# A change to a kernel

A Trainium2 kernel in raw Bass. Each change is traced through the code before it is run; then its result is given, and at the end why.

## The inputs

From the reference program:

~~~python
kernel_name = 'mk_seq_postln_d1_jaxref_r4_91b065'
~~~

The reference program's inputs, by name, type and shape:

~~~text
L0_attn_hidden_states: float32 [8, 1024, 256]
L0_attn_Wq: float32 [256, 256]
L0_attn_bq: float32 [256]
L0_attn_Wk: float32 [256, 256]
L0_attn_bk: float32 [256]
L0_attn_Wv: float32 [256, 256]
L0_attn_bv: float32 [256]
L0_attn_Wo: float32 [256, 256]
L0_attn_bo: float32 [256]
L0_ffn_ln1_g: float32 [256]
L0_ffn_ln1_b: float32 [256]
L0_ffn_w1: float32 [1024, 256]
L0_ffn_b1: float32 [1024]
L0_ffn_ln2_g: float32 [1024]
L0_ffn_ln2_b: float32 [1024]
L0_ffn_w2: float32 [256, 1024]
L0_ffn_b2: float32 [256]
~~~

## The kernel

This version passes the check below. Parts that the changes do not touch are left out, as marked.

~~~python
from contextlib import ExitStack
import concourse.bass as bass
from concourse import mybir
F32 = mybir.dt.float32
F32R = mybir.dt.float32r
ALU = mybir.AluOpType
ACT = mybir.ActivationFunctionType
AX = mybir.AxisListType
P = 128
ATTN_EPS = 1e-6
LN_EPS = 1e-5
SCALE_FLOOR = 1e-5
class Uses:
    def __init__(self, first, bank, banks):
        self.first, self.bank, self.banks, self.k = first, bank, banks, 0
    def take(self):
        k = self.k
        self.k += 1
        return self.first + k, (self.bank + k) % self.banks
class Half:
    def __init__(self, n, lap=0):
        self.n, self.lap, self.par = n, lap, n % 2
    def at(self, per_half, k=0):
        return per_half * self.n + k + 2 * per_half * self.lap
    def ahead(self, d):
        return Half(self.n + d, self.lap)
def block_kernel(nc, x, Wq, bq, Wk, bk, Wv, bv, Wo, bo, ln1_g, ln1_b, w1, b1, ln2_g, ln2_b, w2, b2, out):
    B, S, E = x.shape
    HID = w1.shape[0]
    HEADS = 16
    HD = E // HEADS
    TOK = 512
    NH = B * S // TOK
    NT = TOK // P
    EC = E // P
    HC = HID // P
    HB = P // HD
    AW = P + HB
    VW = P + 4
    assert S == 2 * TOK and EC == 2 and HC == 8 and NT == 4 and NH % 2 == 0 and NH >= 6
    T_PRO, M_PRO, F_PRO = 17, 2 * NT, 2 * EC
    T_AT, M_AT, F_AT = [T_PRO], [M_PRO], [F_PRO]
# ... lines 43 to 47 left out
    T_PER, M_PER, F_PER = T_AT[3] - T_AT[2], M_AT[3] - M_AT[2], F_AT[3] - F_AT[2]
    assert (2 * T_PER) % 3 == 0 and M_PER % 2 == 0 and F_PER % 2 == 0
    def t_uses(h):
        return Uses(T_AT[h.n] + 2 * T_PER * h.lap, T_AT[h.n] % 3, 3)
    def m_uses(h):
        return Uses(M_AT[h.n] + 2 * M_PER * h.lap, M_AT[h.n] % 2, 2)
    def f_uses(h):
        return Uses(F_AT[h.n] + 2 * F_PER * h.lap, F_AT[h.n] % 2, 2)
    def after(eng, sem, count):
        if not isinstance(count, int) or count > 0:
            eng.wait_ge(sem, count)
    x_v = x.rearrange("b s e -> (b s) e").rearrange("(n p t) e -> p n t e", p=P, t=NT)
    out_v = out.rearrange("b s e -> (b s) e").rearrange("(n p t) e -> p n t e", p=P, t=NT)
    with ExitStack() as ctx:
        def sb(name, shape, dt=F32):
            return ctx.enter_context(nc.sbuf_tensor(name, shape, dt))
        def sem(name):
            return ctx.enter_context(nc.semaphore(name))
        T = [ctx.enter_context(nc.psum_tensor(f"T{i}", [P, 512], F32)) for i in range(3)]
        M = [ctx.enter_context(nc.psum_tensor(f"M{i}", [P, 512], F32)) for i in range(2)]
        F = [ctx.enter_context(nc.psum_tensor(f"F{i}", [P, 512], F32)) for i in range(2)]
        state = ctx.enter_context(nc.psum_tensor("state", [P, 512], F32))
# ... lines 70 to 82 left out
        VEC = {"bq": (0, EC), "g1": (EC, EC), "c1": (2 * EC, EC), "b1": (3 * EC, HC),
               "g2": (3 * EC + HC, HC), "c2": (3 * EC + 2 * HC, HC)}
        NV = 3 * EC + 3 * HC
# ... lines 86 to 109 left out
        x_in = sb("x_in", [P, 2, NT, E])
        xt_hi = sb("xt_hi", [P, EC, TOK], F32R)
        xt_lo = sb("xt_lo", [P, EC, TOK], F32R)
        q_t = sb("q_t", [P, 2, EC, TOK])
# ... lines 114 to 182 left out
        attn_step = sem("attn_step")
        a_hi_made = sem("a_hi_made")
        x_bo_made = sem("x_bo_made")
        ln1_step = sem("ln1_step")
# ... lines 187 to 203 left out
        def vcol(name, k):
            return vec[:, VEC[name][0] + k:VEC[name][0] + k + 1]
        def f32(ap):
            return ap.bitcast(F32)
        def load_vectors(eng, vectors):
            for name, v in vectors:
                at, n = VEC[name]
                eng.dma_start(vec_rows[at:at + n, :], v.rearrange("(c p) -> c p", p=P)).then_inc(vec_loaded, 16)
# ... lines 212 to 214 left out
            def load_x(h):
                sp.dma_start(x_in[:, h.par], x_v[:, h.at(1)]).then_inc(x_loaded[h.par], 16)
            def load_w(i, w):
                sp.dma_start(w_raw[i][:, 0:EC, :], w.rearrange("(c p) e -> p c e", p=P)).then_inc(w_loaded[i], 16)
# ... lines 219 to 236 left out
            def half(h):
                if h.n + 4 < NH:
                    sp.wait_ge(t_filled, T_AT[h.n] + 2 * T_PER * h.lap)
                    sp.wait_ge(x_bo_made, h.at(1, 3))
                    load_x(h.ahead(4))
                if h.n >= 2:
                    store(h.ahead(-2))
            def store(h):
                sp.wait_ge(out_made, h.at(NT, NT))
                sp.dma_start(out_v[:, h.at(1)], y2[:, h.par]).then_inc(out_free[h.par], 16)
# ... lines 247 to 263 left out
        def _(pool):
# ... lines 265 to 280 left out
            def rows_plus_bo(h):
                pool.wait_ge(x_loaded[h.par], 16 * (h.n // 2 + 1) + 16 * h.lap)
                pool.tensor_tensor(x_bo[:, h.par], x_in[:, h.par], bo_all[:, None, :].to_broadcast([P, NT, E]),
                                   ALU.add).then_inc(x_bo_made, 1)
            pool.wait_ge(rows_loaded, 64)
            rows_plus_bo(Half(0))
            rows_plus_bo(Half(1))
            def carry_wait():
                pool.tensor_tensor(pool_unused[:], minus_ones[:, 0:1], minus_ones[:, 0:1], ALU.mult)
            def power2(h):
                pool.wait_ge(ln2_step, h.at(NT + 2, NT + 2))
                pool.tensor_tensor(r2[:], var2[:], minus_half[:], ALU.pow).then_inc(r2_made, 1)
                pool.wait_ge(r2_made, h.at(3, 1))
                pool.tensor_tensor(r2_step[:], r2[:], step[:, 1:2].to_broadcast([P, NT]), ALU.mult).then_inc(r2_made, 1)
                pool.wait_ge(r2_made, h.at(3, 2))
                pool.tensor_tensor(shift2[:], minus_mean2[:], r2_step[:], ALU.mult).then_inc(r2_made, 1)
            def take_mean2(h):
                for t in range(NT + 1):
                    if t < NT:
                        pool.wait_ge(r2_made, h.at(3, 3))
                        if t >= 2:
                            pool.wait_ge(x1_c_made, h.at(NT, t - 1))
                        pool.tensor_tensor(mean_rows[:, t % 2], c_all[:], shift2[:, t:t + 1].to_broadcast([P, E]),
                                           ALU.mult).then_inc(mean_rows_made, 1)
                    if t >= 1:
                        pool.wait_ge(mean_rows_made, h.at(NT, t))
                        pool.tensor_tensor(x1_e[:, h.par, t - 1], x1_e[:, h.par, t - 1], mean_rows[:, (t - 1) % 2],
                                           ALU.add).then_inc(x1_c_made, 1)
            def power3(h):
                pool.wait_ge(ln3_step, h.at(2 * NT + 1, 2 * NT + 1))
                after(pool, out_made, h.at(NT))
                pool.tensor_tensor(r3[:], var3[:], minus_half[:], ALU.pow).then_inc(r3_made, 1)
                pool.wait_ge(r3_made, h.at(3, 1))
                pool.tensor_tensor(mean_r3[:], mv3[:, :, 0], r3[:], ALU.mult).then_inc(r3_made, 1)
                pool.wait_ge(r3_made, h.at(3, 2))
                pool.tensor_tensor(shift3[:], mean_r3[:], minus_ones[:], ALU.mult).then_inc(r3_made, 1)
            def make_out(h):
                pool.wait_ge(r3_made, h.at(3, 3))
                for t in range(NT):
                    if t == 0:
                        carry_wait()
                    pool.tensor_scalar(y2[:, h.par, t], y2[:, h.par, t], r3[:, t:t + 1], shift3[:, t:t + 1],
                                       ALU.mult, ALU.add).then_inc(out_made, 1)
            def power1(h):
                pool.wait_ge(ln1_step, h.at(2 * NT + 2, 2 * NT + 2))
                pool.tensor_tensor(r1[:, 1], var1[:, 1], minus_half[:], ALU.pow).then_inc(r1_made, 1)
                pool.tensor_tensor(r1[:, 0], var1[:, 0], minus_half[:], ALU.pow).then_inc(r1_made, 1)
                pool.wait_ge(r1_made, h.at(4, 2))
                pool.tensor_tensor(mean_r1[:], mv1[:, :, 0], r1[:, 0], ALU.mult).then_inc(r1_made, 1)
                pool.wait_ge(r1_made, h.at(4, 3))
                pool.tensor_tensor(shift1[:], mean_r1[:], minus_ones[:], ALU.mult).then_inc(r1_made, 1)
            def first_rows(h):
                for t in range(NT):
                    pool.tensor_scalar(x1_e[:, h.par, t], y1[:, t], r1[:, 0, t:t + 1], shift1[:, t:t + 1],
                                       ALU.mult, ALU.add).then_inc(x1_made, 1)
                if h.n == 0:
                    pool.wait_ge(consts_made, 2)
                pool.wait_ge(x1_made, h.at(NT, NT))
                pool.tensor_tensor(x1_e[:, h.par], x1_e[:, h.par], e_all[:, None, :].to_broadcast([P, NT, E]),
                                   ALU.add).then_inc(x1_e_made, 1)
            def half(h):
                power1(h)
                pool.wait_ge(r1_made, h.at(4, 4))
                if h.n >= 1:
                    power2(h.ahead(-1))
                    pool.wait_ge(x1_e_made, h.at(1, 0))
                    take_mean2(h.ahead(-1))
                rows_plus_bo(h.ahead(2))
                if h.n >= 2:
                    power3(h.ahead(-2))
                first_rows(h)
                if h.n >= 2:
                    make_out(h.ahead(-2))
            half(Half(0))
            half(Half(1))
            with pool.Fori(0, LAPS) as lap:
                half(Half(2, lap))
                half(Half(3, lap))
            for n in PEELED:
                half(Half(n))
            a, b = Half(NH - 2), Half(NH - 1)
            pool.wait_ge(x1_e_made, a.n)
            power2(a.ahead(-1))
            take_mean2(a.ahead(-1))
            power1(a)
            pool.wait_ge(r1_made, a.at(4, 4))
            first_rows(a)
            power3(a.ahead(-2))
            make_out(a.ahead(-2))
            power1(b)
            pool.wait_ge(r1_made, b.at(4, 4))
            first_rows(b)
            power2(a)
            take_mean2(a)
            power3(b.ahead(-2))
            make_out(b.ahead(-2))
            pool.wait_ge(x1_e_made, NH)
            power2(b)
            take_mean2(b)
            power3(a)
            power3(b)
        @block.tensor
        def _(pe):
            def turn(tu, tiles):
                u, bank = tu.take()
                after(pe, t_drained, u - 2)
                for at, src in tiles:
                    mm = pe.transpose(T[bank][:, at * P:at * P + P], src, ident[:])
                mm.then_inc(t_filled, 1)
            def turn_x(h, tu):
                pe.wait_ge(x_loaded[h.par], 16 * (h.n // 2 + 1) + 16 * h.lap)
                for c in range(EC):
                    turn(tu, [(t, x_in[:, h.par, t, c * P:c * P + P]) for t in range(NT)])
            def project_q(h, c, fu):
                _, bank = fu.take()
                if h.n >= 3:
                    pe.wait_ge(gelu_made, h.ahead(-3).at(HC, HC - EC + c + 1))
                elif h.n >= 1:
                    pe.wait_ge(q_made, (h.n - 1) * EC + c + 1)
                k = 0
                for ec in range(EC):
                    for w, xt in ((wq_hi, xt_hi), (wq_hi, xt_lo), (wq_lo, xt_hi)):
                        mm = pe.matmul(F[bank][:], w[:, ec, c * P:c * P + P], xt[:, ec],
                                       start=(k == 0), stop=(k == 3 * EC - 1))
                        k += 1
                mm.then_inc(f_filled, 1)
            def project_kv(t, mu):
                u, bank = mu.take()
                after(pe, m_drained, u - 1)
                k = 0
                for ec in range(EC):
                    for xt, w in ((xt_hi, wkv_hi), (xt_lo, wkv_hi), (xt_hi, wkv_lo)):
                        pe.matmul(M[bank][:], xt[:, ec, t * P:t * P + P], w[:, ec], start=(k == 0), stop=False)
                        k += 1
                pe.matmul(M[bank][:, 0:E], ones_r[:], bk_parts[:], start=False, stop=True).then_inc(m_filled, 1)
            def sum_state(h, kv_drained):
                if h.par == 0 and h.n >= 2:
                    pe.wait_ge(kv_made, (h.n // 2) * 2 * EC + 2 * EC * h.lap)
                pe.wait_ge(m_drained, kv_drained)
                for t in range(NT):
                    for c in range(EC):
                        first = h.par == 0 and t == 0
                        last = h.par == 1 and t == NT - 1
                        mm = pe.matmul(state[:, c * AW:c * AW + P + 1], k_sb[:, t, c * P:c * P + P],
                                       v_sb[:, t, c, 0:P + 1], start=first and c == 0, stop=last,
                                       skip_group_check=True)
                if h.par == 1:
                    mm.then_inc(state_summed, 1)
            def attend(h, t, tu):
                if t == 0:
                    pe.wait_ge(kv_made, (h.n // 2 + 1) * 2 * EC + 2 * EC * h.lap)
                    pe.wait_ge(q_made, h.at(EC, EC))
                u, bank = tu.take()
                pe.wait_ge(t_drained, u - 2)
                for c in range(EC):
                    mm = pe.matmul(T[bank][:, c * AW:c * AW + AW], q_t[:, h.par, c, t * P:t * P + P],
                                   kv[:, c], start=True, stop=True)
                mm.then_inc(t_filled, 1)
            def project_o(t, mu, at_hi=at_hi, at_lo=at_lo):
                u, bank = mu.take()
                pe.wait_ge(m_drained, u - 1)
                k = 0
                for ec in range(EC):
                    for a, w in ((at_hi, wo_hi), (at_lo, wo_hi), (at_hi, wo_lo)):
                        mm = pe.matmul(M[bank][:, 0:E], a[:, ec, t * P:t * P + P], w[:, ec],
                                       start=(k == 0), stop=(k == 3 * EC - 1))
                        k += 1
                mm.then_inc(m_filled, 1)
            def turn_gelu(h, part, t, tu):
                pe.wait_ge(gelu_made, h.at(HC, part * 4 + 4))
                turn(tu, [(i, g[:, part * 4 + i, t * P:t * P + P]) for i in range(4)])
            def feed_1(h, j, fu):
                _, bank = fu.take()
                if j >= EC:
                    pe.wait_ge(gelu_made, h.at(HC, j - 1))
                elif h.n < NH - 2:
                    pe.wait_ge(q_made, h.ahead(2).at(EC, j + 1))
                else:
                    pe.wait_ge(gelu_made, h.ahead(-1).at(HC, HC - EC + j + 1))
                k = 0
                for ec in range(EC):
                    for part in (ht_hi, ht_lo):
                        mm = pe.matmul(F[bank][:], w1_t[:, ec, j * P:j * P + P], part[:, ec],
                                       start=(k == 0), stop=(k == 2 * EC - 1))
                        k += 1
                mm.then_inc(f_filled, 1)
            def feed_2(h, t, mu):
                u, bank = mu.take()
                if h.n < NH - 1:
                    pe.wait_ge(g_lo_made, h.at(HC, HC))
                pe.wait_ge(m_drained, u - 1)
                for j in range(HC):
                    if h.n == NH - 1:
                        pe.wait_ge(g_lo_made, h.at(HC, j + 1))
                    for part in (g_hi, g_lo):
                        mm = pe.matmul(M[bank][:, 0:E], part[:, h.par, j, t * P:t * P + P], w2_t[:, j],
                                       start=(j == 0 and part is g_hi), stop=(j == HC - 1 and part is g_lo))
                mm.then_inc(m_filled, 1)
            pe.wait_ge(setup_made, 10)
            tu, mu, fu = Uses(0, 0, 3), Uses(0, 0, 2), Uses(0, 0, 2)
            def turn_square(i):
                pe.wait_ge(w_loaded[i], 16)
                turn(tu, [(ec * EC + oc, w_raw[i][:, oc, ec * P:ec * P + P]) for ec in range(EC) for oc in range(EC)])
            w1_q = w1_raw.rearrange("p a (b e) -> p (a b) e", e=E)
            w2_q = w2_raw.rearrange("p (c a) e -> p c (a e)", c=EC)
            def turn_w1(ec, tu):
                for q in range(2):
                    turn(tu, [(i, w1_q[:, 4 * q + i, ec * P:ec * P + P]) for i in range(4)])
            def turn_w2(q, tu):
                turn(tu, [(i * EC + dc, w2_q[:, dc, (2 * q + i) * P:(2 * q + i) * P + P])
                          for i in range(2) for dc in range(EC)])
# ... lines 492 to 535 left out
            def w2_times_rows(tu):
                u, bank = tu.take()
                pe.wait_ge(t_drained, u)
                for j in range(HC):
                    for part in (gc2_hi, gc2_lo):
                        mm = pe.matmul(T[bank][0:2, 0:E], part[:, j], w2_t[:, j],
                                       start=(j == 0 and part is gc2_hi), stop=(j == HC - 1 and part is gc2_lo))
                mm.then_inc(t_filled, 1)
            def spread_rows(tu):
                u, bank = tu.take()
                pe.wait_ge(t_drained, u)
                for i in range(2):
                    mm = pe.matmul(T[bank][:, i * E:i * E + E], pick[:, i], ce_rows[:], start=True, stop=True)
                mm.then_inc(t_filled, 1)
            def half(h):
                tu, mu, fu = t_uses(h), m_uses(h), f_uses(h)
                near, late = h.n < NH - 2, h.n >= 1
                if near:
                    pe.wait_ge(t_drained, tu.first - (NT if late else 0))
                    project_q(h.ahead(2), 0, fu)
                attend(h, 0, tu)
                attend(h, 1, tu)
                if h.n >= 2:
                    feed_2(h.ahead(-2), NT - 1, mu)
                attend(h, 2, tu)
                attend(h, 3, tu)
                attn_drained = tu.first + tu.k
                if near:
                    project_kv(0, mu)
                pe.wait_ge(t_drained, attn_drained)
                for c in range(EC):
                    turn(tu, [(t, attn[:, t, c * P:c * P + P]) for t in range(NT)])
                a_turned = tu.first + tu.k
                if near:
                    project_kv(1, mu)
                    project_q(h.ahead(2), 1, fu)
                if late:
                    turn_gelu(h.ahead(-1), 1, 0, tu)
                else:
                    pe.wait_ge(prep, PREP_TERN2)
                    turn_w2(0, tu)
                pe.wait_ge(t_drained, a_turned)
                for t in range(NT):
                    project_o(t, mu)
                for t in range(1, NT):
                    if late:
                        turn_gelu(h.ahead(-1), 1, t, tu)
                    else:
                        turn_w2(t, tu)
                if near:
                    for t in range(2, NT):
                        project_kv(t, mu)
                    kv_drained = mu.first + mu.k
                pe.wait_ge(z_made, h.at(NT, NT))
                for c in range(EC):
                    turn(tu, [(t, z[:, t, c * P:c * P + P]) for t in range(NT)])
                h_turned = tu.first + tu.k
                if late:
                    feed_2(h.ahead(-1), 0, mu)
                else:
                    w2_times_rows(tu)
                if near:
                    sum_state(h.ahead(2), kv_drained)
                pe.wait_ge(t_drained, h_turned)
                for j in range(HC):
                    feed_1(h, j, fu)
                    if late and j in FEED_2_AFTER:
                        feed_2(h.ahead(-1), 1 + FEED_2_AFTER.index(j), mu)
                    if h.n == 0 and j == 1:
                        spread_rows(tu)
                    if j == 2 and h.n < NH - 3:
                        turn_x(h.ahead(3), tu)
                    if j >= 4:
                        turn_gelu(h, 0, j - 4, tu)
            half(Half(0))
            half(Half(1))
            with pe.Fori(0, LAPS) as lap:
                half(Half(2, lap))
                half(Half(3, lap))
            for n in PEELED:
                half(Half(n))
            a, b = Half(NH - 2), Half(NH - 1)
            tu, mu, fu = t_uses(a), m_uses(a), f_uses(a)
            def turn_attn(tu):
                pe.wait_ge(t_drained, tu.first + tu.k)
                for c in range(EC):
                    turn(tu, [(t, attn[:, t, c * P:c * P + P]) for t in range(NT)])
                return tu.first + tu.k
            def turn_z(h, tu):
                pe.wait_ge(z_made, h.at(NT, NT))
                for c in range(EC):
                    turn(tu, [(t, z[:, t, c * P:c * P + P]) for t in range(NT)])
                return tu.first + tu.k
            feed_2(a.ahead(-2), NT - 1, mu)
            for t in range(NT):
                turn_gelu(a.ahead(-1), 1, t, tu)
            attend(a, 0, tu)
            attend(a, 1, tu)
            feed_2(a.ahead(-1), 0, mu)
            attend(a, 2, tu)
            attend(a, 3, tu)
            feed_2(a.ahead(-1), 1, mu)
            a_turned = turn_attn(tu)
            feed_2(a.ahead(-1), 2, mu)
            pe.wait_ge(t_drained, a_turned)
            for t in range(NT):
                project_o(t, mu)
            attend(b, 0, tu)
            attend(b, 1, tu)
            feed_2(a.ahead(-1), 3, mu)
            h_turned = turn_z(a, tu)
            attend(b, 2, tu)
            attend(b, 3, tu)
            b_attended = tu.first + tu.k
            pe.wait_ge(t_drained, h_turned)
            for j in range(HC):
                feed_1(a, j, fu)
                if j == 1:
                    a_turned = turn_attn(tu)
                if j == 3:
                    pe.wait_ge(t_drained, a_turned)
                    for t in range(NT):
                        project_o(t, mu, xt_hi, xt_lo)
                if j >= 4:
                    turn_gelu(a, 0, j - 4, tu)
            h_turned = turn_z(b, tu)
            for t in range(NT):
                turn_gelu(a, 1, t, tu)
            feed_2(a, 0, mu)
            pe.wait_ge(t_drained, h_turned)
            for j in range(HC):
                feed_1(b, j, fu)
                if 1 <= j <= 3:
                    feed_2(a, j, mu)
                if j >= 4:
                    turn_gelu(b, 0, j - 4, tu)
            for t in range(NT):
                turn_gelu(b, 1, t, tu)
            for t in range(NT):
                feed_2(b, t, mu)
        @block.scalar
        def _(act):
            def hi_parts(sem_made, dst, tu, scale=None):
                for c in range(EC):
                    u, bank = tu.take()
                    act.wait_ge(t_filled, u + 1)
                    act.activation(dst[:, c], T[bank][:], ACT.Identity,
                                   scale=1.0 if scale is None else vcol(scale, c)).then_inc(sem_made, 1)
            def exps_q(h, c, fu):
                u, bank = fu.take()
                act.wait_ge(f_filled, u + 1)
                after(act, q_made, h.ahead(-1).at(EC, c + 1))
                act.activation(exp_q[:, c], F[bank][:], ACT.Relu, scale=-1.0,
                               bias=minus_bq[:, c:c + 1]).then_inc(relu_q_made, 1)
                act.wait_ge(relu_q_made, h.at(EC, c + 1))
                act.activation(exp_q[:, c], exp_q[:, c], ACT.Exp, scale=-1.0).then_inc(exp_q_made, 1)
            def keys_values(h, t, mu):
                u, bank = mu.take()
                act.wait_ge(m_filled, u + 1)
                act.activation(v_sb[:, t, :, 0:P], M[bank][:, E:2 * E].rearrange("p (c m) -> p c m", c=EC),
                               ACT.Identity)
                after(act, m_drained, u - 1)
                act.activation(exp_k[:, t % 2], M[bank][:, 0:E], ACT.Relu, scale=-1.0,
                               bias=ones[:, 0:1]).then_inc(relu_k_made, 1)
                act.wait_ge(relu_k_made, h.at(NT, t + 1))
                act.activation(exp_k[:, t % 2], exp_k[:, t % 2], ACT.Exp, scale=-1.0).then_inc(exp_k_made, 1)
            def make_gelu(h, j, fu):
                u, bank = fu.take()
                act.wait_ge(f_filled, u + 1)
                if h.n >= 1 and j % 4 == 0:
                    act.wait_ge(g_lo_made, h.ahead(-1).at(HC, j + 4))
                act.activation(g[:, j], F[bank][:], ACT.Gelu, scale=step[:, 0:1],
                               bias=b1_all[:, j:j + 1]).then_inc(gelu_made, 1)
            def make_g_hi(h, j):
                act.wait_ge(gelu_made, h.at(HC, j + 1))
                act.activation(g_hi[:, h.par, j], g[:, j], ACT.Identity, scale=vcol("g2", j)).then_inc(g_hi_made, 1)
            tu, mu, fu = Uses(0, 0, 3), Uses(0, 0, 2), Uses(0, 0, 2)
            def weight_hi(dst):
                u, bank = tu.take()
                act.wait_ge(t_filled, u + 1)
                act.activation(dst, T[bank][:].rearrange("p (c e) -> p c e", c=EC),
                               ACT.Identity).then_inc(w_hi_made, 1)
            load_vectors(act, (("bq", bq), ("g1", ln1_g), ("c1", ln1_b)))
            act.wait_ge(setup_made, 10)
            act.activation(table[:, 1:2], ones[:, 0:1], ACT.Exp)
            weight_hi(wq_hi[:])
            hi_parts(x_hi_made, xt_hi, tu)
            weight_hi(wkv_hi[:, :, 0:E])
            weight_hi(wkv_hi[:, :, E:2 * E])
            tu.take()
            act.wait_ge(prep, PREP_VEC)
            for c in range(EC):
                exps_q(Half(0), c, fu)
            for t in range(NT):
                keys_values(Half(0), t, mu)
            tu.take()
            hi_parts(x_hi_made, xt_hi, tu)
            weight_hi(wo_hi[:])
            for _ in range(4):
                tu.take()
            for c in range(EC):
                exps_q(Half(1), c, fu)
            for t in range(NT):
                keys_values(Half(1), t, mu)
            hi_parts(x_hi_made, xt_hi, tu)
            act.wait_ge(prep, PREP_END)
            def half(h):
                tu, mu, fu = t_uses(h), m_uses(h), f_uses(h)
                near, late = h.n < NH - 2, h.n >= 1
                for t in range(NT):
                    tu.take()
                if h.n >= 2:
                    mu.take()
                if near:
                    exps_q(h.ahead(2), 0, fu)
                    keys_values(h.ahead(2), 0, mu)
                hi_parts(a_hi_made, at_hi, tu)
                for t in range(NT):
                    tu.take()
                if near:
                    keys_values(h.ahead(2), 1, mu)
                    exps_q(h.ahead(2), 1, fu)
                for t in range(NT):
                    mu.take()
                if near:
                    keys_values(h.ahead(2), 2, mu)
                    keys_values(h.ahead(2), 3, mu)
                hi_parts(h_hi_made, ht_hi, tu, scale="g1")
                if h.n == 0:
                    for _ in range(2):
                        tu.take()
                act.activation(table[:, 0:1], ones[:, 0:1], ACT.Gelu)
                for j in range(HC):
                    make_gelu(h, j, fu)
                    if j >= 1:
                        make_g_hi(h, j - 1)
                    if j == 3 and h.n < NH - 3:
                        hi_parts(x_hi_made, xt_hi, tu)
                make_g_hi(h, HC - 1)
                if h.n < NH - 3:
                    act.activation(table[:, 1:2], ones[:, 0:1], ACT.Exp)
            half(Half(0))
            half(Half(1))
            with act.Fori(0, LAPS) as lap:
                half(Half(2, lap))
                half(Half(3, lap))
            for n in PEELED:
                half(Half(n))
            a, b = Half(NH - 2), Half(NH - 1)
            tu, fu = t_uses(a), f_uses(a)
            def skip(n):
                for _ in range(n):
                    tu.take()
            skip(2 * NT)
            hi_parts(a_hi_made, at_hi, tu)
            skip(2)
            hi_parts(h_hi_made, ht_hi, tu, scale="g1")
            skip(2)
            for j in range(HC):
                make_gelu(a, j, fu)
                if j >= 1:
                    make_g_hi(a, j - 1)
                if j == 1:
                    hi_parts(a_hi_made, xt_hi, tu)
            make_g_hi(a, HC - 1)
            skip(NT)
            hi_parts(h_hi_made, ht_hi, tu, scale="g1")
            for j in range(HC):
                make_gelu(b, j, fu)
                if j >= 1:
                    make_g_hi(b, j - 1)
            make_g_hi(b, HC - 1)
            def rows_out(h, t, made):
                act.activation(y2[:, h.par, t], y2[:, h.par, t], ACT.Identity, scale=r3[:, t:t + 1],
                               bias=shift3[:, t:t + 1]).then_inc(made, 1)
            act.wait_ge(r3_made, a.at(3, 3))
            for t in range(NT):
                rows_out(a, t, out_made)
            act.wait_ge(r3_made, b.at(3, 3))
            for t in (2, 3):
                rows_out(b, t, last_out_made[1])
        @block.vector
        def _(dve):
            def lo_parts(sem_made, made, hi, lo, tu, scale=None):
                for c in range(EC):
                    u, bank = tu.take()
                    dve.wait_ge(sem_made, made + c + 1)
                    if scale is None:
                        ins = dve.tensor_tensor(lo[:, c], T[bank][:], f32(hi[:, c]), ALU.subtract)
                    else:
                        ins = dve.scalar_tensor_tensor(lo[:, c], T[bank][:], vcol(scale, c), f32(hi[:, c]),
                                                       ALU.mult, ALU.subtract)
                    ins.then_inc(t_drained, 1)
            def make_q(h, c, fu):
                _, bank = fu.take()
                dve.wait_ge(exp_q_made, h.at(EC, c + 1))
                dve.scalar_tensor_tensor(q_t[:, h.par, c], F[bank][:], bq_plus_1[:, c:c + 1], exp_q[:, c],
                                         ALU.add, ALU.max).then_inc(q_made, 1)
            def make_k(h, t, mu):
                _, bank = mu.take()
                dve.wait_ge(exp_k_made, h.at(NT, t + 1))
                dve.tensor_tensor(k_sb[:, t], exp_k[:, t % 2], M[bank][:, 0:E], ALU.max).then_inc(m_drained, 1)
            def carry_wait():
                dve.memset(unused[:, 3:4], 0.0)
            def make_kv(h):
                done = (h.n // 2) + h.lap
                dve.wait_ge(state_summed, done + 1)
                sums = state[:, 0:EC * AW].rearrange("p (c w) -> p c w", c=EC)
                dve.tensor_copy(k_sum[:], sums[:, :, P:P + 1]).then_inc(state_step, 1)
                dve.wait_ge(state_step, 3 * done + 1)
                for c in range(EC):
                    dve.scalar_tensor_tensor(kv_raw[:, c], bv_all[:, c * P:c * P + P], k_sum[:, c],
                                             state[:, c * AW:c * AW + P], ALU.mult, ALU.add).then_inc(state_step, 1)
                dve.wait_ge(state_step, 3 * done + 3)
                for c in range(EC):
                    dve.tensor_tensor(kv[:, c, 0:P], kv_raw[:, c], head_mask[:].rearrange("p h m -> p (h m)"),
                                      ALU.mult).then_inc(kv_made, 1)
                    dve.tensor_scalar(kv[:, c, P:AW], head_mask[:, :, 0], k_sum[:, c], None,
                                      ALU.mult).then_inc(kv_made, 1)
            def attn_sums(bank):
                return T[bank][:, 0:EC * AW].rearrange("p (c w) -> p c w", c=EC)
            def make_attn(h, tu, pair):
                tiles = [(t, *tu.take()) for t in (pair, pair + 1)]
                for t, u, bank in tiles:
                    dve.wait_ge(t_filled, u + 1)
                    dve.tensor_scalar(den[:, t].rearrange("p (c h) -> p c h", c=EC), attn_sums(bank)[:, :, P:AW],
                                      ATTN_EPS, None, ALU.add).then_inc(attn_step, 1)
                for i, (t, u, bank) in enumerate(tiles):
                    dve.wait_ge(attn_step, h.at(2 * NT, 2 * pair + 1 + i))
                    dve.reciprocal(inv_den[:, t], den[:, t]).then_inc(attn_step, 1)
                for i, (t, u, bank) in enumerate(tiles):
                    dve.wait_ge(attn_step, h.at(2 * NT, 2 * pair + 3 + i))
                    dve.tensor_tensor(attn[:, t].rearrange("p (c h m) -> p c h m", c=EC, h=HB),
                                      attn_sums(bank)[:, :, 0:P].rearrange("p c (h m) -> p c h m", h=HB),
                                      inv_den[:, t].rearrange("p (c h) -> p c h", c=EC)[:, :, :, None]
                                      .to_broadcast([P, EC, HB, HD]), ALU.mult).then_inc(t_drained, 1)
            def gelu_stats(part, t, tu):
                u, bank = tu.take()
                dve.wait_ge(t_filled, u + 1)
                dve.bn_stats(st2[:, t, part], T[bank][:]).then_inc(t_drained, 1)
            def gelu_moments(h, stats_drained):
                dve.wait_ge(t_drained, stats_drained)
                after(dve, r2_made, h.at(3, 0))
                carry_wait()
                for t in range(NT):
                    dve.bn_aggr(mv2[:, t], st2[:, t].rearrange("p a s -> p (a s)")).then_inc(ln2_step, 1)
                dve.wait_ge(ln2_step, h.at(NT + 2, NT))
                dve.tensor_scalar(var2[:], mv2[:, :, 1], LN_EPS, None, ALU.add).then_inc(ln2_step, 1)
                dve.tensor_scalar(minus_mean2[:], mv2[:, :, 0], -1.0, None, ALU.mult).then_inc(ln2_step, 1)
            def make_y1(h, mu):
                dve.wait_ge(x_bo_made, h.at(1, 1))
                after(dve, x1_made, h.at(NT, 0))
                for t in range(NT + 1):
                    if t < NT:
                        u, bank = mu.take()
                        dve.wait_ge(m_filled, u + 1)
                        dve.tensor_tensor(y1[:, t], M[bank][:, 0:E], x_bo[:, h.par, t], ALU.add).then_inc(m_drained, 1)
                    if t >= 1:
                        dve.wait_ge(m_drained, u if t < NT else u + 1)
                        dve.bn_stats(st1[:, t - 1], y1[:, t - 1]).then_inc(ln1_step, 1)
                dve.wait_ge(ln1_step, h.at(2 * NT + 2, NT))
                carry_wait()
                for t in range(NT):
                    dve.bn_aggr(mv1[:, t], st1[:, t]).then_inc(ln1_step, 1)
                dve.wait_ge(ln1_step, h.at(2 * NT + 2, 2 * NT))
                dve.tensor_scalar(var1[:, 0], mv1[:, :, 1], LN_EPS, None, ALU.add).then_inc(ln1_step, 1)
                dve.tensor_scalar(var1[:, 1], mv1[:, :, 1], 1.0 + LN_EPS, LN_EPS * LN_EPS, ALU.mult,
                                  ALU.add).then_inc(ln1_step, 1)
            def make_z(h):
                if h.n < NH - 2:
                    dve.wait_ge(q_made, h.ahead(2).at(EC, EC))
                dve.wait_ge(r1_made, h.at(4, 1))
                for t in range(NT):
                    dve.tensor_scalar(z[:, t], y1[:, t], mv1[:, t, 0:1], r1[:, 1, t:t + 1], ALU.subtract,
                                      ALU.mult).then_inc(z_made, 1)
            def make_y2(h, t, mu):
                u, bank = mu.take()
                if t == 0:
                    dve.wait_ge(out_free[h.par], 16 * (h.n // 2 + 1) + 16 * h.lap)
                dve.wait_ge(m_filled, u + 1)
                dve.wait_ge(x1_c_made, h.at(NT, t + 1))
                dve.scalar_tensor_tensor(y2[:, h.par, t], M[bank][:, 0:E], r2_step[:, t:t + 1], x1_e[:, h.par, t],
                                         ALU.mult, ALU.add).then_inc(m_drained, 1)
            def y2_stats(h, t):
                dve.bn_stats(st3[:, t], y2[:, h.par, t]).then_inc(ln3_step, 1)
            def y2_variance(h):
                after(dve, r3_made, h.at(3, 0))
                dve.wait_ge(ln3_step, h.at(2 * NT + 1, NT))
                carry_wait()
                for t in range(NT):
                    dve.bn_aggr(mv3[:, t], st3[:, t]).then_inc(ln3_step, 1)
                dve.wait_ge(ln3_step, h.at(2 * NT + 1, 2 * NT))
                dve.tensor_scalar(var3[:], mv3[:, :, 1], LN_EPS, None, ALU.add).then_inc(ln3_step, 1)
            def y2_moments(h, drained):
                dve.wait_ge(m_drained, drained)
                for t in range(NT):
                    y2_stats(h, t)
                y2_variance(h)
            def make_g_lo(h, j):
                dve.wait_ge(g_hi_made, h.at(HC, j + 1))
                dve.scalar_tensor_tensor(g_lo[:, h.par, j], g[:, j], vcol("g2", j), f32(g_hi[:, h.par, j]), ALU.mult,
                                         ALU.subtract).then_inc(g_lo_made, 1)
            steps = [0]
            def done(ins):
                steps[0] += 1
                ins.then_inc(prep, 1)
            def settled():
                dve.wait_ge(prep, steps[0])
            tu, mu, fu = Uses(0, 0, 3), Uses(0, 0, 2), Uses(0, 0, 2)
            def weight_lo(n, hi, lo):
                u, bank = tu.take()
                dve.wait_ge(w_hi_made, n)
                dve.tensor_tensor(lo, T[bank][:].rearrange("p (c e) -> p c e", c=EC), f32(hi),
                                  ALU.subtract).then_inc(t_drained, 1)
            dve.wait_ge(setup_made, 10)
            weight_lo(1, wq_hi[:], wq_lo[:])
            lo_parts(x_hi_made, 0, xt_hi, xt_lo, tu)
            weight_lo(2, wkv_hi[:, :, 0:E], wkv_lo[:, :, 0:E])
            weight_lo(3, wkv_hi[:, :, E:2 * E], wkv_lo[:, :, E:2 * E])
# ... lines 955 to 971 left out
            assert steps[0] == PREP_BK
            def sum_abs(i, w, first, end):
                dve.wait_ge(ffn_loaded[i], 16)
                done(dve.tensor_reduce(abs_part[:, i, first:end],
                                       w.rearrange("p a (b e) -> p (a b) e", e=E)[:, first:end], AX.X, ALU.add,
                                       apply_absolute_value=True))
            def round_w(i, w):
                settled()
                done(dve.tensor_scalar(w, w, quant[:, i:i + 1], ROUND, ALU.mult, ALU.add))
            def clip_w(w):
                settled()
                done(dve.tensor_scalar(w, w, ROUND, 1.0, ALU.subtract, ALU.min))
# ... lines 984 to 1002 left out
            done(dve.reciprocal(step[:], quant[:]))
            lo_parts(x_hi_made, EC, xt_hi, xt_lo, tu)
            round_w(0, w1_raw)
            weight_lo(4, wo_hi[:], wo_lo[:])
            clip_w(w1_raw)
            assert steps[0] == PREP_TERN1
            def clip_w1(ec):
                for q in range(2):
                    u, bank = tu.take()
                    dve.wait_ge(t_filled, u + 1)
                    dve.tensor_scalar(w1_t[:, ec, q * 512:q * 512 + 512], T[bank][:], -1.0, None,
                                      ALU.max).then_inc(t_drained, 1)
            def clip_w2(q, tu):
                u, bank = tu.take()
                dve.wait_ge(t_filled, u + 1)
                dve.tensor_scalar(w2_t[:, 2 * q:2 * q + 2], T[bank][:].rearrange("p (i e) -> p i e", i=2), -1.0, None,
                                  ALU.max).then_inc(t_drained, 1)
# ... lines 1020 to 1038 left out
            make_k(Half(1), 3, mu)
            lo_parts(x_hi_made, 2 * EC, xt_hi, xt_lo, tu)
            u, bank = tu.take()
            dve.wait_ge(t_filled, u + 1)
# ... lines 1043 to 1052 left out
            def make_ce_rows(tu):
                u, bank = tu.take()
                dve.wait_ge(t_filled, u + 1)
                dve.tensor_copy(ce_rows[:], T[bank][0:2, 0:E]).then_inc(t_drained, 1)
            def make_ce(tu):
                u, bank = tu.take()
                dve.wait_ge(t_filled, u + 1)
                dve.tensor_copy(c_all[:], T[bank][:, 0:E]).then_inc(consts_made, 1)
                dve.scalar_tensor_tensor(e_all[:], T[bank][:, E:2 * E], step[:, 1:2], b2_all[:], ALU.mult,
                                         ALU.add).then_inc(consts_made, 1)
                dve.wait_ge(consts_made, 2)
                dve.memset(unused[:, 2:3], 0.0).then_inc(t_drained, 1)
            def half(h):
                tu, mu, fu = t_uses(h), m_uses(h), f_uses(h)
                near, late = h.n < NH - 2, h.n >= 1
                make_attn(h, tu, 0)
                if h.n >= 2:
                    make_y2(h.ahead(-2), NT - 1, mu)
                make_attn(h, tu, 2)
                if near:
                    make_q(h.ahead(2), 0, fu)
                    make_k(h.ahead(2), 0, mu)
                lo_parts(a_hi_made, h.at(EC), at_hi, at_lo, tu)
                if near:
                    make_k(h.ahead(2), 1, mu)
                if late:
                    gelu_stats(1, 0, tu)
                else:
                    clip_w2(0, tu)
                make_y1(h, mu)
                if near:
                    make_q(h.ahead(2), 1, fu)
                if late:
                    gelu_stats(1, 1, tu)
                else:
                    clip_w2(1, tu)
                make_z(h)
                for t in (2, 3):
                    if late:
                        gelu_stats(1, t, tu)
                    else:
                        clip_w2(t, tu)
                    if near:
                        make_k(h.ahead(2), t, mu)
                stats_drained = tu.first + tu.k
                lo_parts(h_hi_made, h.at(EC), ht_hi, ht_lo, tu, scale="g1")
                if h.n == 0:
                    make_ce_rows(tu)
                if late:
                    gelu_moments(h.ahead(-1), stats_drained)
                if h.n >= 2:
                    y2_moments(h.ahead(-2), mu.first + mu.k)
                if near and h.par == 1:
                    make_kv(h.ahead(2))
                for j in range(HC):
                    if late and j == 0:
                        make_y2(h.ahead(-1), 0, mu)
                    if j >= 4:
                        gelu_stats(0, j - 4, tu)
                    make_g_lo(h, j)
                    if h.n == 0 and j == 1:
                        make_ce(tu)
                    if late and j in FEED_2_AFTER:
                        t = 1 + FEED_2_AFTER.index(j)
                        make_y2(h.ahead(-1), t, mu)
                    if j == 2 and h.n < NH - 3:
                        lo_parts(x_hi_made, h.ahead(3).at(EC), xt_hi, xt_lo, tu)
            half(Half(0))
            half(Half(1))
            with dve.Fori(0, LAPS) as lap:
                half(Half(2, lap))
                half(Half(3, lap))
            for n in PEELED:
                half(Half(n))
            a, b = Half(NH - 2), Half(NH - 1)
            tu, mu = t_uses(a), m_uses(a)
            for t in range(NT):
                gelu_stats(1, t, tu)
            make_y2(a.ahead(-2), NT - 1, mu)
            gelu_moments(a.ahead(-1), tu.first + tu.k)
            make_attn(a, tu, 0)
            make_attn(a, tu, 2)
            make_y2(a.ahead(-1), 0, mu)
            lo_parts(a_hi_made, a.at(EC), at_hi, at_lo, tu)
            make_y2(a.ahead(-1), 1, mu)
            make_y2(a.ahead(-1), 2, mu)
            make_y1(a, mu)
            make_attn(b, tu, 0)
            make_z(a)
            make_y2(a.ahead(-1), 3, mu)
            lo_parts(h_hi_made, a.at(EC), ht_hi, ht_lo, tu, scale="g1")
            make_attn(b, tu, 2)
            y2_moments(a.ahead(-2), mu.first + mu.k)
            for j in range(HC):
                if j == 2:
                    lo_parts(a_hi_made, b.at(EC), xt_hi, xt_lo, tu)
                if j == 3:
                    make_y1(b, mu)
                if j >= 4:
                    gelu_stats(0, j - 4, tu)
                make_g_lo(a, j)
                if j == 4:
                    make_z(b)
            lo_parts(h_hi_made, b.at(EC), ht_hi, ht_lo, tu, scale="g1")
            for t in range(NT):
                gelu_stats(1, t, tu)
            gelu_moments(a, tu.first + tu.k)
            y2_moments(a.ahead(-1), mu.first + mu.k)
            for j in range(HC):
                if 1 <= j <= 4:
                    make_y2(a, j - 1, mu)
                if j >= 4:
                    gelu_stats(0, j - 4, tu)
                make_g_lo(b, j)
            for t in range(NT):
                gelu_stats(1, t, tu)
            gelu_moments(b, tu.first + tu.k)
            y2_moments(a, mu.first + mu.k)
            for t in range(NT):
                make_y2(b, t, mu)
                dve.wait_ge(m_drained, mu.first + mu.k)
                if t == 0:
                    dve.wait_ge(r3_made, b.at(3, 0))
                y2_stats(b, t)
            y2_variance(b)
            dve.wait_ge(r3_made, b.at(3, 1))
            for t in (0, 1):
                dve.tensor_scalar(y2[:, b.par, t], y2[:, b.par, t], mv3[:, t, 0:1], r3[:, t:t + 1], ALU.subtract,
                                  ALU.mult).then_inc(last_out_made[0], 1)
PREP_VEC = 5
PREP_BK = 9
PREP_ABS = 13
PREP_TERN1 = 17
PREP_TERN2 = 23
PREP_END = 27
X_TURNED = (3, 9)
ROUND = 1.5 * 2 ** 23
FEED_2_AFTER = (1, 3)
LAPS = 5
PEELED = (12, 13)
_INS = ['L0_attn_hidden_states', 'L0_attn_Wq', 'L0_attn_bq', 'L0_attn_Wk', 'L0_attn_bk', 'L0_attn_Wv', 'L0_attn_bv',
        'L0_attn_Wo', 'L0_attn_bo', 'L0_ffn_ln1_g', 'L0_ffn_ln1_b', 'L0_ffn_w1', 'L0_ffn_b1', 'L0_ffn_ln2_g',
        'L0_ffn_ln2_b', 'L0_ffn_w2', 'L0_ffn_b2']
def kernel(**inputs):
    import numpy as _np
    import concourse.bacc as _bacc
    from concourse import mybir as _mybir
    from concourse.bass_utils import run_bass_kernel_spmd as _run
    nc = _bacc.Bacc("TRN2", target_bir_lowering=False, num_devices=1)
    arrays, args = {}, []
    for name in _INS:
        a = _np.ascontiguousarray(inputs[name])
        arrays[f"in_{name}"] = a
        args.append(nc.dram_tensor(f"in_{name}", a.shape, _mybir.dt.from_np(a.dtype), kind="ExternalInput").ap())
    shape = inputs['L0_attn_hidden_states'].shape
    args.append(nc.dram_tensor("out_0", shape, _mybir.dt.float32, kind="ExternalOutput").ap())
    block_kernel(nc, *args)
    r = _run(nc, [arrays], core_ids=[0])
    return r.results[0]["out_0"]
~~~

## The check

Each version is built for the chip and then run in the instruction-level simulator with its race detector on. The run must end, and the outputs must be finite and agree with the reference within bounds. A version can fail by a data race, a semaphore race, a deadlock, NaN or inf, wrong values, a read of memory that it has not written, or a refusal by the build. The simulator fills memory that was never written with NaN and refuses most reads of bytes that still belong to an earlier tile.

## Change 1, to the kernel above

~~~diff
--- before.py
+++ after.py
@@ -650,7 +650,7 @@
             pe.wait_ge(t_drained, h_turned)
             for j in range(HC):
                 feed_1(a, j, fu)
-                if j == 1:
+                if j == 0:
                     a_turned = turn_attn(tu)
                 if j == 3:
                     pe.wait_ge(t_drained, a_turned)
@@ -659,18 +659,22 @@
                 if j >= 4:
                     turn_gelu(a, 0, j - 4, tu)
             h_turned = turn_z(b, tu)
-            for t in range(NT):
-                turn_gelu(a, 1, t, tu)
             feed_2(a, 0, mu)
+            turn_gelu(a, 1, 0, tu)
+            turn_gelu(a, 1, 1, tu)
             pe.wait_ge(t_drained, h_turned)
             for j in range(HC):
                 feed_1(b, j, fu)
-                if 1 <= j <= 3:
-                    feed_2(a, j, mu)
+                if j < 2:
+                    turn_gelu(a, 1, 2 + j, tu)
+                if j == 2:
+                    feed_2(a, 1, mu)
                 if j >= 4:
                     turn_gelu(b, 0, j - 4, tu)
             for t in range(NT):
                 turn_gelu(b, 1, t, tu)
+                if t % 2 == 1:
+                    feed_2(a, 2 + t // 2, mu)
             for t in range(NT):
                 feed_2(b, t, mu)
         @block.scalar
@@ -793,10 +797,10 @@
             skip(2)
             for j in range(HC):
                 make_gelu(a, j, fu)
+                if j == 0:
+                    hi_parts(a_hi_made, xt_hi, tu)
                 if j >= 1:
                     make_g_hi(a, j - 1)
-                if j == 1:
-                    hi_parts(a_hi_made, xt_hi, tu)
             make_g_hi(a, HC - 1)
             skip(NT)
             hi_parts(h_hi_made, ht_hi, tu, scale="g1")
@@ -1142,10 +1146,11 @@
             make_y2(a.ahead(-1), 3, mu)
             lo_parts(h_hi_made, a.at(EC), ht_hi, ht_lo, tu, scale="g1")
             make_attn(b, tu, 2)
-            y2_moments(a.ahead(-2), mu.first + mu.k)
             for j in range(HC):
-                if j == 2:
+                if j == 0:
                     lo_parts(a_hi_made, b.at(EC), xt_hi, xt_lo, tu)
+                if j == 6:
+                    y2_moments(a.ahead(-2), mu.first + mu.k)
                 if j == 3:
                     make_y1(b, mu)
                 if j >= 4:
@@ -1157,16 +1162,21 @@
             for t in range(NT):
                 gelu_stats(1, t, tu)
             gelu_moments(a, tu.first + tu.k)
-            y2_moments(a.ahead(-1), mu.first + mu.k)
             for j in range(HC):
-                if 1 <= j <= 4:
-                    make_y2(a, j - 1, mu)
+                if j == 1:
+                    y2_moments(a.ahead(-1), mu.first + mu.k)
+                if 3 <= j <= 4:
+                    make_y2(a, j - 3, mu)
                 if j >= 4:
                     gelu_stats(0, j - 4, tu)
                 make_g_lo(b, j)
-            for t in range(NT):
-                gelu_stats(1, t, tu)
+            gelu_stats(1, 0, tu)
+            gelu_stats(1, 1, tu)
+            make_y2(a, 2, mu)
+            gelu_stats(1, 2, tu)
+            gelu_stats(1, 3, tu)
             gelu_moments(b, tu.first + tu.k)
+            make_y2(a, 3, mu)
             y2_moments(a, mu.first + mu.k)
             for t in range(NT):
                 make_y2(b, t, mu)
~~~

### Trace

1. The diff, hunk by hunk.
   - PE, loop of `feed_1(a, j, fu)`: `turn_attn(tu)` (attn of b into two T banks, `t_filled`) moves from j == 1 to j == 0.
   - PE, after `turn_z(b, tu)`: `feed_2(a, 0, mu)` goes ahead of the `turn_gelu(a, 1, ...)` calls. Those become two before the wait on `h_turned` and two at j = 0 and 1. `feed_2(a, 1)` goes to j == 2, and `feed_2(a, 2)` and `feed_2(a, 3)` go between the `turn_gelu(b, 1, t)` calls.
   - ACT: `hi_parts(a_hi_made, xt_hi, tu)` moves from j == 1 to j == 0, after `make_gelu(a, 0)`.
   - DVE, first tail loop: `lo_parts(a_hi_made, ...)` moves from j == 2 to j == 0. `y2_moments(a.ahead(-2), ...)` moves from before the loop to j == 6 (`m_drained`, `st3`, `mv3`, `var3`, `ln3_step`).
   - DVE, second tail loop: `y2_moments(a.ahead(-1), ...)` moves to j == 1, `make_y2(a, 0)` and `make_y2(a, 1)` go to j = 3 and 4, and `make_y2(a, 2)` and `make_y2(a, 3)` go among the later statistics.
   - ACT's later code and the whole Pool block are unchanged.

2. Numbers. `LAPS = 5` runs halves 2 to 11 in pairs and `PEELED` is (12, 13). So `NH` = 16, a is `Half(14)` and b is `Half(15)`, both with lap 0. For these, `h.at(per_half, k)` is per_half * n + k.

3. PE and ACT move of the attn turn. Does it still meet its data? `turn_attn` begins with `pe.wait_ge(t_drained, tu.first + tu.k)`, which covers `attend(b, 2)` and `attend(b, 3)`. DVE drains them in `make_attn(b, tu, 2)`, which still stands before its loop. ACT takes the two banks in `hi_parts` after `make_gelu(a, 0)`, and PE fills F for j = 0 before the turn. DVE's `lo_parts` at j == 0 waits on `a_hi_made` 31 and 32, which need only that ACT work. The T order on all three engines is attn of b, then the part-0 gelu turns from j = 4. This closes without a cycle.

4. Is `xt_hi` free one step earlier? Its last projection readers are `project_kv(t, mu)` for half 15, issued in `half(13)`. The values that DVE drained from M and F for half 15 come before `make_z(13)` and the later T drains that PE has already waited on. `project_o(t, mu, xt_hi, xt_lo)` stays at j == 3, after `pe.wait_ge(t_drained, a_turned)`, which requires both lo parts. Closed.

5. The M sequence in the first tail loop. `y2_moments` takes no M bank and, of the M semaphores, only waits for `m_drained` at `mu.first + mu.k`. At j == 6 that count includes `make_y1(b, mu)`'s four drains, all issued earlier by DVE and completing without any later DVE instruction. The wait by itself is satisfiable.

6. Who needs `y2_moments(Half(12))`? It supplies `ln3_step`.
   - Per half it adds four from `y2_stats`, four from `bn_aggr` and one from `dve.tensor_scalar(var3[:], ...)`, nine in all.
   - `half(h)` calls it for `h.ahead(-2)` at n = 2 to 13, that is for halves 0 to 11. On entry to the tail `ln3_step` is therefore 108.
   - Pool's `power3(a.ahead(-2))` does `pool.wait_ge(ln3_step, h.at(2 * NT + 1, 2 * NT + 1))`, which is 9 * 12 + 9 = 117.

   Those nine increments come only from the moved call.

7. Where does Pool stand while it waits for 117? Its tail order is `power2(a.ahead(-1))`, `take_mean2(a.ahead(-1))`, `power1(a)`, `first_rows(a)`, `power3(a.ahead(-2))`, `make_out(a.ahead(-2))`, `power1(b)`. No `power1(b)` instruction can be issued until the wait for 117 passes, since Pool executes this one stream in order.

8. Does DVE need `power1(b)` before j == 6? In the unchanged part of the first tail loop stands `if j == 4: make_z(b)`. `make_z` skips the `q_made` wait since 15 is not below `NH - 2`, then does `dve.wait_ge(r1_made, h.at(4, 1))`, which is 4 * 15 + 1 = 61. `r1_made` gains four per half: two powers, `mean_r1` and `shift1`. After `power1(a)` it stands at 4 * 15 = 60. The 61st increment is the first `pow` of `power1(b)`.

9. Running DVE by hand.
   - j = 0: `lo_parts` of b's attn, `make_g_lo(a, 0)`.
   - j = 1, 2: `make_g_lo`.
   - j = 3: `make_y1(b)`. It waits `x_bo_made` 16 (from `rows_plus_bo(h.ahead(2))` in Pool's half 13) and `x1_made` 60 (given by `first_rows(a)`, before Pool's `power3`), so it completes and `ln1_step` reaches 160.
   - j = 4: `gelu_stats(0, 0)`, `make_g_lo(a, 4)`, then `make_z(b)` waits for `r1_made` >= 61.

   Pool sits at `ln3_step` >= 117 with 108 present. DVE's nine increments are at j == 6, behind the wait. Neither can move.

10. Could another engine break it? Every printed `r1_made` increment is in Pool's `power1`, and every printed `ln3_step` increment is in DVE's `y2_stats` and `y2_variance`. ACT and PE supply neither. In the earlier text, `y2_moments(a.ahead(-2))` stood before the loop, so 117 was reached before `make_z(b)`. The cycle does not depend on timing.

11. The remaining places, briefly. In the second tail loop `make_y2(a, 0)` sits at j == 3 on DVE, after `y2_moments(a.ahead(-1))`. Its M drain comes before PE's `feed_2(a, 1)` fill is consumed, and `feed_2` waits `m_drained` at u - 1, so two banks suffice for the pair. The T order on PE (part-1 turns of a, then b's part 0, then b's part 1) matches `gelu_stats` on DVE, and ACT's `skip(NT)` only comes after z of b. This region is never reached.

12. Is an earlier race possible? Before the stall the new orders are the attn turn and its hi and lo parts, closed in steps 3 and 4. The delayed reads of `y2[:, 0]` meet no writer before the stall, as Pool's `make_out(a.ahead(-2))` is behind the wait for `ln3_step` 117 and `make_y2(a, 0)` waits for `out_free[0]`. The left-out lines define setup, stores and semaphores and do not alter the two waits found. The forecast is a certain deadlock on every schedule: DVE in `make_z(b)` on `r1_made` 61 and Pool in `power3` of half 12 on `ln3_step` 117.

Verdict before the run: it deadlocks (chance of passing: 2 in 100).

### Result

The version deadlocked.

~~~text
DeadlockException: Deadlock detected!
simulate(): machine quiescent with 17 timeline(s) still parked — deadlock:
  core 0 I-139: parked on SemWait { wait: SyncWait { sync_type: semaphore, id: 146, ant_name: Some("out_made"), wait_mode: sem_ge_imm, wait_value: Some(52), wait_reg: None }, receive_overhead_ns: 0 }
  core 0 I-3049: parked on SemWait { wait: SyncWait { sync_type: semaphore, id: 137, ant_name: Some("z_made"), wait_mode: sem_ge_imm, wait_value: Some(64), wait_reg: None }, receive_overhead_ns: 12 }
  core 0 I-4148: parked on SemWait { wait: SyncWait { sync_type: semaphore, id: 114, ant_name: Some("t_filled"), wait_mode: sem_ge_imm, wait_value: Some(292), wait_reg: None }, receive_overhead_ns: 8 }
  core 0 I-5591: parked on SemWait { wait: SyncWait { sync_type: semaphore, id: 132, ant_name: Some("r1_made"), wait_mode: sem_ge_imm, wait_value: Some(61), wait_reg: None }, receive_overhead_ns: 7 }
[cut]
~~~

## Trying a fix

Steps 8 to 10 found it: I-5591's `r1_made` 61 is DVE in `make_z(b)`, behind which `ln3_step` 117 never comes. The repair tried here puts `y2_moments` of half 12 before `make_z(b)`. Separately, `make_y2(a, 3)` must precede `gelu_moments(b)`, which frees Pool to overwrite `r2_step`.

~~~diff
--- before.py
+++ after.py
@@ -1150,5 +1150,5 @@
                 if j == 0:
                     lo_parts(a_hi_made, b.at(EC), xt_hi, xt_lo, tu)
-                if j == 6:
+                if j == 3:
                     y2_moments(a.ahead(-2), mu.first + mu.k)
                 if j == 3:
@@ -1176,6 +1176,6 @@
             gelu_stats(1, 2, tu)
             gelu_stats(1, 3, tu)
+            make_y2(a, 3, mu)
             gelu_moments(b, tu.first + tu.k)
-            make_y2(a, 3, mu)
             y2_moments(a, mu.first + mu.k)
             for t in range(NT):
~~~

At j == 3 the statistics of half 12 bring `ln3_step` to 117 before `make_z(b)`, so Pool can reach `power1(b)`. The deadlock hid a race: `power2(b)` could rewrite `r2_step` while `make_y2(a, 3)` reads it; the swap puts that read first. PE issues `feed_2(a, 3)` after the last gelu turn, so the bank order holds. The remaining risk is an ordering in the reordered tail that the deadlock kept from running. Chance of passing: 88 in 100.

The patched version passed the check.

The run confirms that the patched version ends with correct values in the simulator; it was not run on a chip. Both hunks cure by order. The first gives up part of the delay: `y2_moments` of half 12 runs at j == 3, not j == 6. Moving Pool's `power3(a.ahead(-2))` and `make_out(a.ahead(-2))` behind `first_rows(b)` could have kept it. No run tested the first hunk alone, so the `r2_step` race rests on reading.

## Why change 1 failed

A wait can be met only if its supplier can issue the increment without first needing something that stands behind that wait. Vector and Pool each run one in-order stream here, and `y2_moments` ahead of the loop kept the two orders compatible before the change.

A chip would hang too (not run): both waits are unsatisfiable, which the Trainium skill's page "Debugging Trainium Hangs" lists as a cause of hangs.

The trace in hindsight. The forecast was right, by the true cause. Steps 6 to 9 decided it, and their counts hold.

Step 1 is false in one detail: `feed_2(a, 3, mu)` does not go between the `turn_gelu(b, 1, t)` calls. It is issued at t = 3, after the last of them.

Step 4 is false in one detail: "The values that DVE drained from M and F for half 15 come before `make_z(13)`". In `half(h)`, `make_k(h.ahead(2), t, mu)` for t = 2 and 3 stands after `make_z(h)`. The later T drains still close the doubt.

Step 12 leaned on left-out lines for "do not alter the two waits found"; the printed wait at 61 supports the Vector side. The first result says nothing about the second tail loop of step 11, which was never reached. Step 11 is false in one detail: Scalar's `skip(NT)` stands before `hi_parts(h_hi_made, ...)` for z of b, not after it. It also missed a second fault by reading: `make_y2(a, 3, mu)` reads `r2_step` behind `gelu_moments(b, ...)`, whose `ln2_step` increments let Pool's `power2(b)` overwrite it.

To carry over. When a block that increments a semaphore is moved later on one engine, list the waits it now stands behind, and check whether the engine that waits for it must pass that wait before it can supply them.
